# Tensor-engine selection of the expert weights: loading the packed expert codes, forming the register-addressed weight operands, and their use in the expert matmuls

A Trainium2 kernel in raw Bass, reviewed for correctness before it was run.

## The reference

~~~python
import numpy as np
import jax
import jax.numpy as jnp
def _softmax(x, axis=-1):
    return jax.nn.softmax(x, axis=axis)
def _gelu(x):
    return jax.nn.gelu(x, approximate=True)
def _silu(x):
    return jax.nn.silu(x)
def _sigmoid(x):
    return jax.nn.sigmoid(x)
def _layernorm(x, axis=-1, eps=1e-05):
    m = jnp.mean(x, axis=axis, keepdims=True)
    v = jnp.var(x, axis=axis, keepdims=True)
    return (x - m) / jnp.sqrt(v + eps)
def _scatter_add(tgt, idx, src, axis=0):
    return tgt.at[idx].add(src)
def _segment_sum(src, seg, n):
    return jax.ops.segment_sum(src, seg, n)
kernel_name = 'mk_conv_attn_hybrid_d2_conv_nchw256_r4_57004c'
def setup_inputs(seed: int=0):
    np.random.seed(seed)
    _w = jnp.asarray
    def _rec_inputs():
        import jax
        import jax.numpy as jnp
        _gk = jax.random.key(seed)
        x = -0.0002023 + 1 * jax.random.normal(jax.random.fold_in(_gk, 1), (8, 64, 56, 56), jnp.float32)
        return x
    x = _rec_inputs()
    def _L0_conv_setup():
        import jax, jax.numpy as jnp
        import numpy as np
        KH, KW = (3, 3)
        PAD = 1
        STRIDE = 1
        IN_CH, OUT_CH = (64, 64)
        SPARSITY = 0.9
        key = jax.random.key(seed)
        kx, kw, km = jax.random.split(key, 3)
        x = jax.random.normal(kx, (8, IN_CH, 56, 56), dtype=jnp.float32)
        in_feats = IN_CH * KH * KW
        w_dense = jax.random.normal(kw, (OUT_CH, in_feats), dtype=jnp.float32) * 0.05
        mask = (jax.random.uniform(km, (OUT_CH, in_feats)) > SPARSITY).astype(jnp.float32)
        weight = w_dense * mask
        return {'x': x, 'weight': weight}
    _L0_conv_all = _L0_conv_setup()
    _L0_conv_in = {k: v for k, v in _L0_conv_all.items() if k in ('weight',)}
    del _L0_conv_all
    def _L1_attn_setup():
        import jax, jax.numpy as jnp
        import numpy as np
        B, S, D = (4, 1024, 64)
        key = jax.random.key(seed)
        ks = jax.random.split(key, 7)
        s = 1.0 / np.sqrt(D)
        return {'x': jax.random.normal(ks[0], (B, S, D), dtype=jnp.float32), 'Wq': jax.random.normal(ks[1], (D, D), dtype=jnp.float32) * s, 'bq': jax.random.normal(ks[2], (D,), dtype=jnp.float32) * s, 'Wk': jax.random.normal(ks[3], (D, D), dtype=jnp.float32) * s, 'bk': jax.random.normal(ks[4], (D,), dtype=jnp.float32) * s, 'Wv': jax.random.normal(ks[5], (D, D), dtype=jnp.float32) * s, 'bv': jax.random.normal(ks[6], (D,), dtype=jnp.float32) * s}
    _L1_attn_all = _L1_attn_setup()
    _L1_attn_in = {k: v for k, v in _L1_attn_all.items() if k in ('Wq', 'bq', 'Wk', 'bk', 'Wv', 'bv')}
    del _L1_attn_all
    def _L1_ffn_setup():
        import jax, jax.numpy as jnp
        import numpy as np
        D_MODEL = 64
        N_EXPERTS = 16
        HIDDEN = 128
        SCALE = 0.02
        key = jax.random.key(seed)
        ks = jax.random.split(key, 5)
        x = jax.random.normal(ks[0], (4, 2048, D_MODEL), dtype=jnp.float32)
        gate_w = jax.random.normal(ks[1], (D_MODEL, N_EXPERTS), dtype=jnp.float32) * SCALE
        gate_b = jnp.zeros((N_EXPERTS,), dtype=jnp.float32)
        w1 = jax.random.normal(ks[2], (N_EXPERTS, D_MODEL, HIDDEN), dtype=jnp.float32) * SCALE
        w2 = jax.random.normal(ks[3], (N_EXPERTS, D_MODEL, HIDDEN), dtype=jnp.float32) * SCALE
        w3 = jax.random.normal(ks[4], (N_EXPERTS, HIDDEN, D_MODEL), dtype=jnp.float32) * SCALE
        return {'x': x, 'gate_w': gate_w, 'gate_b': gate_b, 'w1': w1, 'w2': w2, 'w3': w3}
    _L1_ffn_all = _L1_ffn_setup()
    _L1_ffn_in = {k: v for k, v in _L1_ffn_all.items() if k in ('gate_w', 'gate_b', 'w1', 'w2', 'w3')}
    del _L1_ffn_all
    return {'x': x, 'L0_conv_weight': _L0_conv_in['weight'], 'L1_attn_Wq': _L1_attn_in['Wq'], 'L1_attn_bq': _L1_attn_in['bq'], 'L1_attn_Wk': _L1_attn_in['Wk'], 'L1_attn_bk': _L1_attn_in['bk'], 'L1_attn_Wv': _L1_attn_in['Wv'], 'L1_attn_bv': _L1_attn_in['bv'], 'L1_ffn_gate_w': _L1_ffn_in['gate_w'], 'L1_ffn_gate_b': _L1_ffn_in['gate_b'], 'L1_ffn_w1': _L1_ffn_in['w1'], 'L1_ffn_w2': _L1_ffn_in['w2'], 'L1_ffn_w3': _L1_ffn_in['w3']}
def reference(x, L0_conv_weight, L1_attn_Wq, L1_attn_bq, L1_attn_Wk, L1_attn_bk, L1_attn_Wv, L1_attn_bv, L1_ffn_gate_w, L1_ffn_gate_b, L1_ffn_w1, L1_ffn_w2, L1_ffn_w3):
    import jax
    import jax.numpy as jnp
    def _L0_conv_ref(x, weight):
        import jax, jax.numpy as jnp
        import numpy as np
        KH, KW = (3, 3)
        PAD = 1
        STRIDE = 1
        IN_CH, OUT_CH = (64, 64)
        SPARSITY = 0.9
        patches = jax.lax.conv_general_dilated_patches(x, filter_shape=(KH, KW), window_strides=(STRIDE, STRIDE), padding=((PAD, PAD), (PAD, PAD)))
        B, F, Ho, Wo = patches.shape
        out = jnp.einsum('of,bfp->bop', weight, patches.reshape(B, F, Ho * Wo))
        return out.reshape(B, weight.shape[0], Ho, Wo)
    def _L1_attn_ref(x, Wq, bq, Wk, bk, Wv, bv):
        import jax, jax.numpy as jnp
        import numpy as np
        B, S, D = (4, 1024, 64)
        q = jnp.einsum('bsd,ed->bse', x, Wq) + bq
        k = jnp.einsum('bsd,ed->bse', x, Wk) + bk
        v = jnp.einsum('bsd,ed->bse', x, Wv) + bv
        scale = 1.0 / jnp.sqrt(jnp.float32(x.shape[-1]))
        scores = jnp.einsum('bqd,bkd->bqk', q, k) * scale
        attn = jax.nn.softmax(scores, axis=-1)
        return jnp.einsum('bqk,bkd->bqd', attn, v)
    def _L1_ffn_ref(x, gate_w, gate_b, w1, w2, w3):
        import jax, jax.numpy as jnp
        import numpy as np
        D_MODEL = 64
        N_EXPERTS = 16
        HIDDEN = 128
        SCALE = 0.02
        n_experts = w1.shape[0]
        logits = jnp.einsum('bsd,de->bse', x, gate_w) + gate_b
        probs = jax.nn.softmax(logits, axis=-1)
        top_probs, top_idx = jax.lax.top_k(probs, 2)
        top_probs = top_probs / jnp.sum(top_probs, axis=-1, keepdims=True)
        dispatch = jnp.sum(jax.nn.one_hot(top_idx, n_experts, dtype=x.dtype) * top_probs[..., None], axis=-2)
        h1 = jnp.einsum('bsd,edh->bseh', x, w1)
        h2 = jnp.einsum('bsd,edh->bseh', x, w2)
        hidden = jax.nn.silu(h1) * h2
        expert_out = jnp.einsum('bseh,eho->bseo', hidden, w3)
        return jnp.einsum('bseo,bse->bso', expert_out, dispatch)
    def _gn(v, G=32, eps=1e-05):
        B_, C_, H_, W_ = v.shape
        g = v.reshape(B_, G, C_ // G, H_, W_)
        m = jnp.mean(g, axis=(2, 3, 4), keepdims=True)
        s = jnp.var(g, axis=(2, 3, 4), keepdims=True)
        return ((g - m) / jnp.sqrt(s + eps)).reshape(v.shape)
    def _ln_c(v, eps=1e-06):
        m = jnp.mean(v, axis=1, keepdims=True)
        s = jnp.var(v, axis=1, keepdims=True)
        return (v - m) / jnp.sqrt(s + eps)
    def _ln_t(v, eps=1e-05):
        m = jnp.mean(v, axis=-1, keepdims=True)
        s = jnp.var(v, axis=-1, keepdims=True)
        return (v - m) / jnp.sqrt(s + eps)
    def _to_tokens(v):
        B_, C_, H_, W_ = v.shape
        return v.reshape(B_, C_, H_ * W_).transpose(0, 2, 1)
    def _from_tokens(t, like):
        B_, C_, H_, W_ = like.shape
        return t.transpose(0, 2, 1).reshape(B_, C_, H_, W_)
    x = x + _L0_conv_ref(_gn(x), L0_conv_weight)
    t = _to_tokens(x)
    t = t + _L1_attn_ref(_ln_t(t), L1_attn_Wq, L1_attn_bq, L1_attn_Wk, L1_attn_bk, L1_attn_Wv, L1_attn_bv)
    t = t + _L1_ffn_ref(_ln_t(t), L1_ffn_gate_w, L1_ffn_gate_b, L1_ffn_w1, L1_ffn_w2, L1_ffn_w3)
    x = _from_tokens(t, x)
    return x
_drawn_inputs = setup_inputs
def setup_inputs(seed=0):
    import zlib
    import numpy as np
    out = dict(_drawn_inputs(seed))
    spreads = {'L1_ffn_gate_b': (0.0, 0.8)}
    factors = {'L1_attn_bq': 3.664,
     'L1_attn_bk': 8.0,
     'L1_ffn_gate_w': 8.0,
     'L1_ffn_w1': 8.0,
     'L1_ffn_w2': 8.0,
     'L1_ffn_w3': 8.0}
    for name, (base, spread) in spreads.items():
        noise = np.random.default_rng([zlib.crc32(name.encode()), seed]).standard_normal(out[name].shape)
        drawn = base * np.exp(spread * noise) if base else spread * noise
        out[name] = jnp.asarray(drawn.astype(out[name].dtype))
    for name, factor in factors.items():
        out[name] = (out[name] * factor).astype(out[name].dtype)
    return out
~~~

## The kernel before

This version passed the check below.

Parts that the change does not touch are left out, as marked.

~~~python
import concourse.bass as bass
from concourse import mybir
from contextlib import ExitStack
f32 = mybir.dt.float32
f32r = mybir.dt.float32r
i32 = mybir.dt.int32
u32 = mybir.dt.uint32
ALU = mybir.AluOpType
ACT = mybir.ActivationFunctionType
AX = mybir.AxisListType
BATCHES, CHANNELS, SIDE = 8, 64, 56
TOKENS = SIDE * SIDE
ROWS = 8
CHUNK = ROWS * SIDE
CHUNKS = TOKENS // CHUNK
ALL = BATCHES * CHUNKS
TILE = 112
PER = CHUNK // TILE
TILES = TOKENS // TILE
PAD = SIDE + 2
TAPS = 9
KERNEL = 3
EXPERTS, HIDDEN, TOP = 16, 128, 2
SLOTS = 128
SORTED_MOST = TOP * TOKENS // SLOTS + EXPERTS - 1
SLICE = -(-SORTED_MOST // CHUNKS)
PAIRS = SLICE // 2
SORTED_TILES = SLICE * CHUNKS
DIGIT = EXPERTS.bit_length() - 1
FX_PARTS = ((0, 3), (3, PAIRS))
FIRST_PART = 4
# ... lines 32 to 42 left out
LONE_PAIRS = 4
GROUPS = [Group(image, 0, CHUNKS, 0, PAIRS) for image in range(BATCHES - 1)]
GROUPS.append(Group(BATCHES - 1, 0, FIRST_PART, 0, LONE_PAIRS))
GROUPS.append(Group(BATCHES - 1, FIRST_PART, CHUNKS - FIRST_PART, 2 * GROUPS[-1].pairs, LONE_PAIRS))
GROUP_SLICES = [(g, k, pairs) for g, group in enumerate(GROUPS) for k, pairs in enumerate(group.slices)]
SLICES = len(GROUP_SLICES)
SLICES_BEFORE = [sum(len(group.slices) for group in GROUPS[:g]) for g in range(len(GROUPS) + 1)]
LONE, DOUBLE = SLICES_BEFORE[BATCHES - 1], SLICES_BEFORE[BATCHES - 2]
SORTED_ROOM = [max(group.tile + 2 * group.pairs for group in GROUPS if group.image % 2 == p) for p in range(2)]
# ... lines 52 to 54 left out
def fx_buffer(e):
    return (e - DOUBLE) % 2 if e >= DOUBLE else 0
def fx_loads(e, part):
    return sum(1 for k in range(e + 1) if fx_buffer(k) == fx_buffer(e) and GROUP_SLICES[k][2] > FX_PARTS[part][0])
OCOLS = CHANNELS + 1
XN2S = CHUNKS + 1
GN_EPS, LN_EPS = 1e-5, 1e-5
ONE = 1
ROWS_MOVED = 16 * TOP * PER
assert SLICE % 2 == 0 and TOKENS % CHUNK == 0
LAG = {"pre": -CHUNKS, "post": 1, "experts": CHUNKS + 4}
SCATTERED_TO = (0, 0, 9, 19, PER * CHUNKS)
COMBINES = {4: ((1, 0),), 5: ((0, 1), (1, 2)), 6: ((0, 3), (1, 4)), 8: ((0, 5), (1, 6))}
COMBINES_LAST = {4: ((1, 0),), 5: ((0, 1), (1, 2)), 6: ((0, 3), (1, 4)), 7: ((0, 5),), 8: ((0, 6),)}
GATHERS = {4: (0, 1), 5: (2, 3), 6: (4, 5), 7: (6,)}
NORM2_AT, NORM1_AT, RSTD_AT = 7, 11, 14
MOVES_AT = {4: (13, 16, 19, 22), 8: (1, 4, 8, 12, 15, 17, 19, 21), 9: (1, 4, 8, 11, 13, 15, 17, 19, 21),
            10: (0, 2, 4, 8, 12, 14, 16, 18, 20, 22)}
MOVES_AT_STORED = (4, 8, 12, 14, 16, 18, 20, 22)
COMBINE_AT, COMBINED_AT = (0, 18, 21), (2, 21, 23)
LATE = ALL + 5
LATE_CHUNK = ALL - 2 * CHUNKS
TURN = LONE + LAG["experts"]
EXPERTS_END = SLICES + LAG["experts"]
CODES_AT = {CHUNKS * (g + 1) + 3: g for g in range(BATCHES - 1)}
CODES_AT.update({GROUPS[-2].routed_at + 1: BATCHES - 1, TURN: BATCHES})
SCATTERS_LAST = {GROUPS[-2].routed_at + 1: (0, 1), GROUPS[-2].routed_at + 2: (2, 3), ALL: (4, 5, 6)}
LAST = LATE + 2 * CHUNKS - 1
STEPS = [(0, "pre", "normed"), (1, "pre", "conv"), (2, "pre", "convolved"), (3, "pre", "tokens"),
# ... lines 84 to 88 left out
EXPERT_STEPS = sorted(
    (3 + 4 * g + at, order, name, g) for g in range(PAIRS) for at, order, name in
    ((0, 1, "fx"), (1, 3, "hidden"), (2, 4, "gated"), (4, 0, "turn"), (min(6, 21 - 4 * g), 5, "down")))
QUERIES, QUERIES_LOW = 4, 3
TOKS = CHUNKS + 2
KEYS = slice(1, CHANNELS)
MAX_TO, MAX_TO_FEW = 22, 21
ASK_AT = 7
GROUP = 4
Z_AFTER = 2
PROBS = 7
KEY_TILES = -(-TOKENS // 128)
COMBINE_AT_LAST, COMBINED_AT_LAST = (KEY_TILES, KEY_TILES + 3), (KEY_TILES + 2, KEY_TILES + 5)
GIVING = TILES - KEY_TILES
OWN = PER - GIVING
GIVEN = 128 - TILE
FILLED = GIVING * TILE // GIVEN
LAST_GROUP = KEY_TILES // GROUP * GROUP - GROUP
assert 0 < GIVING < PER and FILLED <= KEY_TILES - OWN
WIDE = 128
FULL = CHUNK // WIDE
BOTH = FULL * CHUNKS
# ... lines 111 to 139 left out
class At:
# ... lines 141 to 152 left out
    def index(self, stage):
        return min(max(self.n - LAG[stage], 0), SLICES if stage == "experts" else ALL)
    def active(self, stage):
        if stage == "stats":
            return 0 <= self.u + 2 < BATCHES
# ... lines 158 to 204 left out
    def batch(self, stage):
        return GROUPS[self.group()].image if stage == "experts" else (self.n - LAG[stage]) // CHUNKS
    def group(self):
        return GROUP_SLICES[self.index("experts")][0]
    def slice_tile(self):
        return GROUPS[self.group()].tile + GROUP_SLICES[self.index("experts")][1] * 2 * GROUPS[self.group()].size
    def pair_count(self):
        return GROUP_SLICES[self.index("experts")][2]
    def pairs_before(self):
        return sum(pairs for _, _, pairs in GROUP_SLICES[:self.index("experts")])
    def chunk(self, stage):
        if stage == "experts":
            return GROUP_SLICES[self.index("experts")][1]
# ... lines 218 to 239 left out
FIRST = At(-2, CHUNKS - 1)
LEADS = [At(-1, c) for c in range(CHUNKS)]
ZEROS_AT = (1, 2, 3, 4)
ZEROS = [(p, c) for p in range(2) for c in range(-(-SORTED_ROOM[p] // SLICE))]
def build(nc, x, conv_w, wq, bq, wk, bk, wv, bv, gate_w, gate_b, w1, w2, w3, out):
    def scratch(name, shape):
        return nc.dram_tensor(name, shape, f32, kind="Internal").ap()
# ... lines 247 to 252 left out
    with ctx:
        def sb(name, shape, dt=f32):
            return ctx.enter_context(nc.sbuf_tensor(name, shape, dt))
        def pb(name, shape, dt=f32):
            return ctx.enter_context(nc.psum_tensor(name, shape, dt))
# ... lines 258 to 353 left out
        started = ctx.enter_context(nc.semaphore("started"))
# ... lines 355 to 366 left out
        s = {n: ctx.enter_context(nc.semaphore(n)) for n in names}
# ... lines 368 to 391 left out
        def _(sp):
# ... lines 393 to 407 left out
            def load_halo(b, c, count):
# ... lines 409 to 416 left out
                for half in range(2):
                    sp.dma_start(x_now[64 * half:64 * half + 64, count % 2, :],
                                 x_v[b, :, half_of(c, half)]).then_inc(s[f"xh_in{count % 2}"], 16)
            def load_slice(at, part):
                nxt = At(*divmod(at.n + 1, CHUNKS))
                if not nxt.active("experts"):
# ... lines 423 to 428 left out
                if part == 0:
                    for parity in range(2):
                        wait_apart(sp, s[f"scattered{parity}"], moved(GROUPS[nxt.group()].end, parity))
                if e > DOUBLE:
                    wait_apart(sp, s["s_done"], ONE + (BATCHES - 1) * CHUNKS * KEY_TILES)
                    if e > DOUBLE + 1:
                        wait_apart(sp, s["fx_t_done"], ONE + at.pairs_before())
                elif at.active("experts"):
                    wait_apart(sp, s["fx_t_done"], ONE + at.pairs_before() + min(last, at.pair_count()))
                sp.dma_start(fx_of[fx_buffer(e)][:, 2 * first:2 * last, :, :],
                             sorted_x[b % 2][bass.ds((nxt.slice_tile() + 2 * first) * SLOTS, 2 * (last - first) * SLOTS)]
                             .rearrange("(t p) (a c) -> p t a c", p=SLOTS, a=2))\
                    .then_inc(s[("fx_a_in", "fx_b_in", "fx2_a_in", "fx2_b_in")[2 * fx_buffer(e) + part]], 16)
            def load_stats(at):
                n = at.n + 2 * CHUNKS
                if n > CHUNKS:
                    wait_apart(sp, s["stats_done"], ONE + n)
                for half in range(2):
                    sp.dma_start(x_st[64 * half:64 * half + 64, :], x_v[at.u + 2, :, half_of(at.c, half)])\
                        .then_inc(s["x_st_in"], 16)
            def load_expert_weights(pair):
                wait_apart(sp, s["w12_ready"], ONE + pair)
                for half in range(2):
                    for m, w in enumerate((w1, w2)):
                        sp.dma_start((th, up)[m][64 * half:64 * half + 64],
                                     w[bass.ds(pair * 2, 2)].rearrange("e c h -> c e h")).then_inc(s["w12_in"], 16)
            def give(at):
                wait_apart(sp, s["xn_ready"], ONE + at.index("pre") + 1)
# ... lines 457 to 459 left out
            def store_experts(at):
                for mine in at.stores():
                    e, b, many = mine.index("experts"), mine.batch("experts"), 2 * mine.pair_count()
                    wait_apart(sp, s["fy_ready"], ONE + mine.pairs_before() + mine.pair_count())
                    if b >= 2:
                        for parity in range(2):
# ... lines 466 to 471 left out
            def body(at, following=None):
                if at.active("stats"):
                    load_stats(at)
                for _, k in at.combines():
# ... lines 476 to 479 left out
                    sp.dma_start(tc[k % 2][:].rearrange("p a c -> p (a c)"),
                                 kept[bass.ds(k, 1)].rearrange("a p c -> (a p) c")).then_inc(s[f"tc_in{k % 2}"], 16)
                if at.active("post"):
                    r = at.index("post")
# ... lines 484 to 516 left out
            sp.wait_ge(s["stats_done"], ONE + CHUNKS)
            sp.dma_start(w3s[:], w3.rearrange("e h c -> h e c")).then_inc(s["w3_in"], 16)
            for at, nxt in zip(LEADS, LEADS[1:] + [At(0, 0)]):
                after = At(*divmod(nxt.n + 1, CHUNKS))
# ... lines 521 to 529 left out
        def _(pool):
# ... lines 531 to 600 left out
            def gather(k, j):
# ... lines 602 to 605 left out
                for m in range(TOP):
                    g.indirect_dma_start(
                        out=got[k % 2][m][:, j, :], out_offset=None, in_=sorted_y[b % 2][0:GROUPS[group_of(k)].room * SLOTS],
                        in_offset=bass.IndirectOffsetOnAxis(ap=slot[:, b % 4, m, tile:tile + 1], axis=0)).then_inc(s[f"gathered{k % 2}"], 16)
            def gather_waits(k, b):
                for parity in range(2):
# ... lines 612 to 658 left out
        def _(act):
# ... lines 660 to 696 left out
            def combined(k):
# ... lines 698 to 700 left out
                if k >= LATE_CHUNK:
                    wait_apart(act, s["out_ready"], ONE + k + 1)
                    act.dma_start(out_v[k // CHUNKS, :, cols(k % CHUNKS)], out_s[:]).then_inc(s["stored"], 16)
                    if k + 2 < ALL:
                        wait_apart(act, s["c_ready"], ONE + k + 1)
                        act.dma_start(tc[k % 2][:].rearrange("p a c -> p (a c)"),
                                      kept[bass.ds(k + 2, 1)].rearrange("a p c -> (a p) c")).then_inc(s[f"tc_in{k % 2}"], 16)
            def expert(at, name, pair):
                f = at.pairs_before() + pair
                if name == "fx":
# ... lines 711 to 718 left out
                elif name == "turn":
                    act.wait_ge(s["ht_done"], ONE + f + 1)
                    act.wait_ge(s["y_done"], ONE + f)
                    a.activation(hidT[:], (ps_x if at.beside else ps_m[0])[:, 0:2 * SLOTS], ACT.Copy).then_inc(s["ht_ready"], 1)
                elif name == "down":
                    act.wait_ge(s["y_done"], ONE + f + 1)
                    if pair == 0:
                        act.wait_ge(s[f"fy_out{at.index('experts') % 2}"], ONE + at.index("experts") // 2 * 16)
                    a.activation(fy[at.index("experts") % 2][:, 2 * pair:2 * pair + 2, :],
                                 (ps_z if at.beside else ps_m[1])[:, 0:2 * CHANNELS].rearrange("p (t c) -> p t c", c=CHANNELS),
# ... lines 729 to 775 left out
        def _(dve):
            v = nc.vector
            dve.wait_ge(started, 1)
            def last_of_image(event):
                return lambda at: event(at.u + 2) if at.static and at.c == CHUNKS - 1 else None
            def expert_weights(pair):
                dve.wait_ge(s["w12_in"], ONE + (pair + 1) * 4 * 16)
                for m, raw in enumerate((th, up)):
                    hi, lo = [part[:, bass.ds(pair * 2, 2), m * HIDDEN:(m + 1) * HIDDEN] for part in w12]
                    v.tensor_copy(hi, raw[:]).then_inc(s["w12_link"], 1)
                    dve.wait_ge(s["w12_link"], ONE + pair * 2 + m + 1)
                    last = v.tensor_tensor(lo, raw[:], hi.bitcast(f32), ALU.subtract)
                last.then_inc(s["w12_ready"], 1)
                dve.wait_ge(s["w12_ready"], ONE + pair + 1)
            def centre(link, source, ln_c, ln_s):
                link(v.tensor_reduce(ln_s[:, 0, :], source, AX.X, ALU.add))
# ... lines 792 to 798 left out
            def stats(at):
# ... lines 800 to 804 left out
                else:
                    dve.wait_ge(s["x_st_in"], ONE + (n - CHUNKS + 1) * 32)
                    v.bn_stats(gn_stats[:, bass.ds(at.c, 1), :].rearrange("p a b -> p (a b)"), x_st[:]).then_inc(s["stats_done"], 1)
                if not (at.static and at.c == CHUNKS - 1):
                    return
# ... lines 810 to 876 left out
            def max_total(n):
                dve.wait_ge(s["max_red"], ONE + passes_before(n + 1))
                dve.wait_ge(s["shiftT_done"], ONE + n)
                if n % CHUNKS % 2:
                    v.tensor_reduce(max_neg[:, FULL + 1:], max_part[n % 2][:, 0:FULL, :], AX.X, ALU.max, negate=True).then_inc(s["maxneg_ready"], 1)
                elif n % CHUNKS < CHUNKS - 1:
                    v.tensor_reduce(max_neg[:, 0:FULL + 1], max_part[n % 2][:], AX.X, ALU.max, negate=True).then_inc(s["maxneg_ready"], 1)
                else:
                    last = slice(0, CHUNK - FULL * WIDE)
                    v.tensor_reduce(max_neg[last, FULL:FULL + 1], max_part[n % 2][last, FULL:FULL + 1, :], AX.X, ALU.max, negate=True)
                    v.tensor_reduce(max_neg[:, 0:FULL], max_part[n % 2][:, 0:FULL, :], AX.X, ALU.max, negate=True).then_inc(s["maxneg_ready"], 1)
            def attended(at):
                r = at.index("post")
# ... lines 890 to 917 left out
            def logits(at):
# ... lines 919 to 927 left out
                link(last, True)
            def picked(at):
                link = Link(dve, s["r_link"], at.index("post") * 4 + 1)
                for j in range(PER):
# ... lines 932 to 942 left out
            def gates_of(at):
                r, b, here = at.index("post"), at.batch("post"), tiles(at.chunk("post"))
                link = Link(dve, s["gates_link"], r * 2)
                dve.wait_ge(s["gate_e_ready"], ONE + r + 1)
# ... lines 947 to 954 left out
            def route_pick(b):
                group = GROUPS[b]
                dve.wait_ge(s["gate_ready"], ONE + group.end)
                v.tensor_tensor(by_expert(b, picks), pick1[:, :, group.part], pick2[:, :, group.part], ALU.add)\
                    .then_inc(s["picks_ready"], 1)
            def route_total(b, link):
# ... lines 961 to 982 left out
            def route_slot(b, link, m):
                here = GROUPS[b].part
                link(v.tensor_tensor(by_expert(b, picks), (pick1, pick2)[m][:, :, here], by_expert(b, upto), ALU.mult))
                link(v.tensor_reduce(slot_f[:, m, here], by_expert(b, picks).rearrange("p e t -> p t e"), AX.X, ALU.add))
            def route_slots(b, link):
                group = GROUPS[b]
                to, found = slot[:, group.image % 4, :, group.part], slot_f[:, :, group.part]
                last = v.tensor_scalar(to, found, float(group.tile * SLOTS), None, ALU.add) if group.tile else v.tensor_copy(to, found)
                last.then_inc(s["slots_ready"], 1)
                dve.wait_ge(s["slots_ready"], ONE + b + 1)
            def route_experts(b, link, part):
                share = SORTED_TILES // 5
                these = slice(part * share, (part + 1) * share)
                ended = flat3(picks)[:, 0:share * EXPERTS].rearrange("p (j e) -> p j e", e=EXPERTS)
                link(v.tensor_tensor(ended, run_end[:].unsqueeze(1).to_broadcast([TILE, share, EXPERTS]),
                                     tile_f[:, these].unsqueeze(2).to_broadcast([TILE, share, EXPERTS]), ALU.is_le))
                link(v.tensor_reduce(tile_expert_f[:, these], ended, AX.X, ALU.add))
                if part == 4:
                    link(v.tensor_scalar(tile_expert_f[:], tile_expert_f[:], float(EXPERTS - 1), None, ALU.min))
                    size = 2 * GROUPS[b].size
                    link(v.tensor_tensor(digits[:, :, 0:size], tile_expert_f[:, 0:CHUNKS * size].rearrange("p (a b) -> p a b", b=size),
                                         digit[:, 0:size].unsqueeze(1).to_broadcast([TILE, CHUNKS, size]), ALU.mult))
                    for m, (first, last) in enumerate(FX_PARTS):
                        one = v.tensor_reduce(code_f[:, :, m], digits[:, :, 2 * first:min(2 * last, size)], AX.X, ALU.add)
                    link(one)
                    v.tensor_copy(codes[:, b % 4, :, :], code_f[:]).then_inc(s["experts_ready"], 1)
            def expert(at, name, pair):
                f = at.pairs_before() + pair
                if name == "gated":
                    dve.wait_ge(s["th_ready"], ONE + f + 1)
                    both = (ps_x if at.beside else ps_s[f % 2])[:].rearrange("p (t m h) -> p t m h", t=2, m=2)
                    v.scalar_tensor_tensor(out=up[:], in0=th[:], scalar=1.0, in1=both[:, :, 0, :],
                                           op0=ALU.add, op1=ALU.mult).then_inc(s["f_link"], 1)
# ... lines 1016 to 1031 left out
            events = {"normed": border, "convolved": conv, "norm1a": norm1a, "norm1b": norm1b,
                      "apply1": apply1, "residual": attended, "norm2a": norm2a, "norm2b": norm2b, "apply2": apply2,
                      "logits": logits, "picked": picked, "compared": compared,
                      "gates": gates_of,
                      "stats": stats, "deviation": last_of_image(deviation), "scale": last_of_image(scale)}
            def body(at):
                b, coded = at.routes, CODES_AT.get(at.n)
                routes = b is not None
                codes_at = {4: 0, 5: 1, 9: 2, 13: 3, 17: 4} if coded is not None else {}
                maxima_at = max_passes(at) if at.ahead else ()
                codes_link = Link(dve, s["rt_link"], (coded or 0) * 25 + 12)
                link = Link(dve, s["rt_link"], (b or 0) * 25)
                experts = expert_steps(at)
                for i in range(at.steps()):
                    for n, m in maxima_at[i] if at.ahead else ():
                        reduces(n, (m,))
                    for step, stage, name in STEPS:
                        if step == i and name in events and at.active(stage):
                            events[name](at)
                    for place, k in at.combines():
                        if i == at.combine_at(place):
                            combine(k)
                    for step, name, mine, pair in experts:
                        if step == i:
                            expert(mine, name, pair)
                    if i in codes_at:
                        route_experts(coded, codes_link, codes_at[i])
# ... lines 1059 to 1077 left out
                    if routes and i == 24:
                        route_slots(b, link)
                assert not routes or link.count == 12, link.count
            stats(FIRST)
            deviation(0)
# ... lines 1083 to 1129 left out
        def _(pe):
# ... lines 1131 to 1133 left out
            def maxima(n, u, which):
                for m in which:
# ... lines 1136 to 1148 left out
                    for first, last, keys in keys_of(u % 2, kb):
                        done = t.matmul(ps_m[before % 2][0:here.stop - here.start, first:last],
                                        q_a[:].rearrange("p a c -> p (a c)")[:, here], keys, start=True, stop=True)
                    done.then_inc(s["max_done"], 1)
            def shift(n):
                pe.wait_ge(s["maxneg_ready"], ONE + n + 1)
                part = CHUNK - FULL * WIDE
                full = [(j, slice(0, WIDE)) for j in range(FULL)]
                tiles = [(FULL, slice(WIDE - part, WIDE))] + [(FULL + 1 + j, here) for j, here in full] if n % CHUNKS % 2 \
                    else full + [(FULL, slice(0, part))]
                first = 0
                for j, here in tiles:
# ... lines 1161 to 1164 left out
            def scores(at, i):
# ... lines 1166 to 1172 left out
                keys, high, low = slice(i * 128, (i + 1) * 128), q_a[:, at.c % QUERIES, :], q_b[:, at.n % QUERIES_LOW, :]
                t.matmul(ps_s[t_of % 2][:, 0:CHUNK], k_a[p][:, keys], high, start=True, stop=False)
                t.matmul(ps_s[t_of % 2][:, 0:CHUNK], k_a[p][:, keys], low, start=False, stop=True).then_inc(s["s_done"], 1)
            def weigh(n, u, first, many=2):
                if first == 0:
# ... lines 1178 to 1222 left out
            def queries(n, u, c):
                bank_y.take(("q_ready", n + 1))
                pe.wait_ge(s["k_ready"], ONE + n + 1)
                for first, last, keys in keys_of(u % 2, c):
                    t.matmul(ps_y[:, first:last], qk_hi[:], keys, start=True, stop=False)
                    done = t.matmul(ps_y[:, first:last], qk_lo[:], keys, start=False, stop=True)
                done.then_inc(s["q_done"], 1)
            def attended(at):
# ... lines 1231 to 1233 left out
                for j in range(PER):
                    last = t.matmul(ps_y[0:TILE, j * OCOLS:(j + 1) * OCOLS], z_s[:, j * TILE:(j + 1) * TILE], w_out[:],
                                    start=True, stop=True)
                last.then_inc(s["outp_done"], 1)
            def turned2(at):
                r = at.index("post")
                bank_y.take(("r_t_ready", r + 1))
                wait_apart(pe, s["r_xn_ready"], ONE + r + 1)
                for j in range(PER):
                    last = t.transpose(ps_y[:, j * TILE:(j + 1) * TILE], xn2[:, r % XN2S * PER + j, :, :].bitcast(f32).rearrange("p a c -> p (a c)"), ident[0:TILE, 0:TILE])
                last.then_inc(s["r_t_done"], 1)
            def gate(at):
                r = at.index("post")
                bank_y.take(("logit_used", r + 1))
                for j in range(PER):
                    last = t.matmul(ps_y[0:TILE, j * EXPERTS:(j + 1) * EXPERTS], xn2T[:, j * TILE:(j + 1) * TILE],
                                    gate_s[:], start=True, stop=True)
                last.then_inc(s["logit_done"], 1)
            def combined(k):
                bank_y.take(("out_ready", k + 1))
                wait_apart(pe, s["c_ready"], ONE + k + 1)
                for j in range(PER):
                    last = t.transpose(ps_y[:, j * TILE:(j + 1) * TILE], t_out[:, j, :], ident[0:TILE, 0:TILE])
                last.then_inc(s["c_t_done"], 1)
            def mean(at):
                if at.static and at.c == CHUNKS - 1:
                    b = at.u + 2
                    bank_y.take(("gn_var_ready", b + 1))
                    pe.wait_ge(s["gn_mean_ready"], ONE + b + 1)
                    t.matmul(ps_y[:, 0:1], pair_mean[:], gn_mv[:, 0:1], start=True, stop=True).then_inc(s["gn_mean_done"], 1)
            def variance(at):
                if at.static and at.c == CHUNKS - 1:
                    b = at.u + 2
                    pe.wait_ge(s["gn_dev_ready"], ONE + b + 1)
                    t.matmul(ps_y[:, 1:2], pair_mean[:], gn_e[:], start=True, stop=True).then_inc(s["gn_var_done"], 1)
            def routed(b, weights):
                many = EXPERTS * GROUPS[b].tiles
                return t.matmul(ps_y[0:TILE, 0:many], weights[:], picks[:].rearrange("p e t -> p (e t)")[:, 0:many], start=True, stop=True)
            def route_total(b):
                bank_y.take(("total_ready", b + 1))
                pe.wait_ge(s["picks_ready"], ONE + b + 1)
                routed(b, ones).then_inc(s["total_done"], 1)
            def route_rank(b):
                bank_y.take(("rank_ready", b + 1))
                routed(b, before).then_inc(s["rank_done"], 1)
            picked = {}
            def expert(at, name, pair):
                f = at.pairs_before() + pair
                if name == "fx":
                    e = at.index("experts")
                    fx_in = (("fx_a_in", "fx_b_in"), ("fx2_a_in", "fx2_b_in"))[fx_buffer(e)]
                    for part in range(2):
                        if pair == FX_PARTS[part][0]:
                            pe.wait_ge(s[fx_in[part]], ONE + fx_loads(e, part) * 16)
                    if pair == 0:
                        pe.wait_ge(s["w3_in"], ONE + 16)
                        pe.wait_ge(s["experts_ready"], ONE + at.group() + 1)
                    bank_z.take(("fxT_ready", f + 1))
                    for j in range(2):
                        last = t.transpose(ps_z[:, j * SLOTS:(j + 1) * SLOTS],
                                           fx_of[fx_buffer(e)][:, 2 * pair + j, :, :].rearrange("p a b -> p (a b)"), ident[:])
                    last.then_inc(s["fx_t_done"], 1)
                    for part, (first, last) in enumerate(FX_PARTS):
                        if pair == first:
                            code = pe.value_load(
                                codes[0:1, at.group() % 4, bass.ds(at.chunk("experts"), 1), part:part + 1]
                                .rearrange("p a b -> p (a b)"), min_val=0, max_val=EXPERTS ** (2 * (last - first)) - 1)
                            for j in range(2 * (last - first)):
                                picked[2 * (f - pair + first) + j] = (code >> (j * DIGIT)) & (EXPERTS - 1)
                elif name == "hidden":
                    (bank_x if at.beside else bank_h[f % 2]).take(("hid_ready", f + 1))
                    pe.wait_ge(s["fxT_ready"], ONE + f + 1)
                    for j in range(2):
                        for part in range(2):
                            last = t.matmul((ps_x if at.beside else ps_s[f % 2])[:, j * 2 * HIDDEN:(j + 1) * 2 * HIDDEN], fxT[:, j * SLOTS:(j + 1) * SLOTS],
                                            w12[part][:, bass.ds(picked[2 * f + j], 1), :].rearrange("p a b -> p (a b)"),
                                            start=(part == 0), stop=(part == 1))
                    last.then_inc(s["h_done"], 1)
                elif name == "turn":
                    (bank_x if at.beside else bank_turn).take(("ht_ready", f + 1))
                    pe.wait_ge(s["hid_ready"], ONE + f + 1)
                    for j in range(2):
                        last = t.transpose((ps_x if at.beside else ps_m[0])[:, j * SLOTS:(j + 1) * SLOTS], hid[:, j, :],
                                           ident[:])
                    last.then_inc(s["ht_done"], 1)
                elif name == "down":
                    (bank_z if at.beside else bank_down).take(("fy_ready", f + 1))
                    pe.wait_ge(s["ht_ready"], ONE + f + 1)
                    for j in range(2):
                        last = t.matmul((ps_z if at.beside else ps_m[1])[:, j * CHANNELS:(j + 1) * CHANNELS], hidT[:, j * SLOTS:(j + 1) * SLOTS],
                                        w3s[:, bass.ds(picked[2 * f + j], 1), :].rearrange("p a b -> p (a b)"),
                                        start=True, stop=True)
                    last.then_inc(s["y_done"], 1)
            events = {"conv": conv, "tokens": tokens, "turned": turned,
                      "attended": attended, "turned2": turned2, "gate": gate, "mean": mean,
                      "variance": variance}
            def body(at):
                pre, post = (at.index(n) for n in ("pre", "post"))
                if at.n <= ALL:
                    bank_x.readers = [("ht_ready", at.pairs_before())]
                    bank_z.readers = [("fy_ready", at.pairs_before()), ("xconv_ready", pre)]
                if at.n == ALL:
                    for bank in bank_h:
                        bank.readers = [("p_ready", ALL * KEY_TILES)]
                    for bank in (bank_turn, bank_down):
                        bank.readers = [("max_red", passes_before(ALL))]
                bank_y.readers = [] if at.attends and at.c else \
                    [("k_ready", pre), ("logit_used", post), ("out_ready", at.combined_before()),
                     ("rank_ready", sum(group.routed_at < at.n for group in GROUPS)),
                     ("gn_var_ready", min(max(at.u + 2, 0), BATCHES))]
                routes = at.routes is not None
                maxima_at = max_passes(at) if at.ahead else ()
                experts = expert_steps(at)
                for i in range(at.steps()):
                    if at.attends:
                        scores(at, i)
                    now = maxima_at[i] if at.ahead else ()
                    for n, m in now[0:1]:
                        maxima(n, n // CHUNKS, (m,))
                    first = i - 1 - GROUP
                    if i % 2 == 1 and 0 <= first < LAST_GROUP and at.attends:
                        weigh(at.n, at.u, first)
                    if i == 1 and at.active("post"):
                        weigh(at.index("post"), at.batch("post"), LAST_GROUP)
                    for n, m in now[1:]:
                        maxima(n, n // CHUNKS, (m,))
                    if i == at.ask_at and at.asks:
                        queries(at.n + 2, *divmod(at.n + 2, CHUNKS))
                    for step, stage, name in STEPS:
                        if step == i and name in events and at.active(stage):
                            events[name](at)
                    for place, k in at.combines():
                        if i == at.combined_at(place):
                            combined(k)
                    for step, name, mine, pair in experts:
                        if step == i:
                            expert(mine, name, pair)
                    if i == at.max_to + 1 and at.ahead:
                        bank_y.take()
                        shift(at.n + 1)
                    if routes and i == 19:
                        route_total(at.routes)
                    if routes and i == 20:
                        route_rank(at.routes)
            mean(FIRST)
            variance(FIRST)
            bank_y.take()
            twice = tok[0:CHANNELS].rearrange("p t c -> p (t c)")
            pe.wait_ge(s["aug_ready"], ONE + 1)
            t.matmul(ps_y[:, 0:128], wq_a[:].rearrange("p a c -> p (a c)"), wk_a[:].rearrange("p a c -> p (a c)"),
                     start=True, stop=True)
            t.transpose(ps_y[:, 128:128 + CHANNELS], wv_a[:].rearrange("p a c -> p (a c)"), ident[0:CHANNELS, 0:CHANNELS])\
                .then_inc(s["qk_prod_done"], 1)
            pe.wait_ge(s["w_twice"], ONE + 1)
            for m in range(6):
                last = t.transpose(ps_x[:, m * CHANNELS:(m + 1) * CHANNELS], twice[:, m * 128:(m + 1) * 128],
                                   ident[0:CHANNELS, 0:CHANNELS])
            last.then_inc(s["wt_done"], 1)
            pe.wait_ge(s["wt_ready"], ONE + 1)
            pe.wait_ge(s["qk_ready"], ONE + 1)
            for place in range(CHUNKS + 1):
                block = range(PER * (place - 2), PER * (place - 1)) if place >= 2 else ()
                maxima(0, 0, block[0:3])
                if place < CHUNKS:
                    conv(LEADS[place])
                if place >= 1:
                    turned(LEADS[place - 1])
                if place < CHUNKS:
                    tokens(LEADS[place])
                if place in (1, 2):
# ... lines 1404 to 1411 left out
def max_passes(at):
    mine = [(at.n + 1, m) for m in range(early(at.n + 1), passes(at.n + 1))]
    many, ahead = len(mine), early(at.n + 2)
    if at.c == 0 or at.routes is not None:
        counts = 5 * [2] + (many - 10) * [1] + ahead * [1]
    elif many <= at.max_to - 1:
        counts = many * [1] + ahead * [1]
    else:
        twice = many - at.max_to
        counts = [1, 1] + twice * [2] + (many - 2 - 2 * twice) * [1] + [ahead // 4, (ahead + 2) // 3 - ahead // 4, ahead // 2]
    mine += [(at.n + 2, m) for m in range(ahead)]
    assert sum(counts) == len(mine) and len(counts) <= KEY_TILES, (at.n, counts, len(mine))
    at_step = [0]
    for many in counts + (KEY_TILES - len(counts)) * [0]:
        at_step.append(at_step[-1] + many)
    return [mine[first:last] for first, last in zip(at_step, at_step[1:])]
INPUTS = ["x", "L0_conv_weight", "L1_attn_Wq", "L1_attn_bq", "L1_attn_Wk", "L1_attn_bk", "L1_attn_Wv", "L1_attn_bv",
          "L1_ffn_gate_w", "L1_ffn_gate_b", "L1_ffn_w1", "L1_ffn_w2", "L1_ffn_w3"]
def kernel(**inputs):
# ... lines 1431 to 1435 left out
    for name in INPUTS:
        a = np.ascontiguousarray(inputs[name])
        arrays[f"in_{name}"] = a
        args.append(nc.dram_tensor(f"in_{name}", a.shape, mybir.dt.from_np(a.dtype), kind="ExternalInput").ap())
    args.append(nc.dram_tensor("out_x", (BATCHES, CHANNELS, SIDE, SIDE), f32, kind="ExternalOutput").ap())
# ... lines 1441 to 1443 left out
~~~

## The change

The expert matmuls pick their weight slices with offsets derived from a packed code held in a tensor-engine register. This version forms those offsets ahead of use. Where the experts run beside attention, each pair's two sets of three weight operands are lowered at odd steps between the score and maxima matmuls, so the register arithmetic no longer sits directly in front of the "hidden" and "down" matmuls. Elsewhere they are formed right after the pair's "fx" transposes, and the later stages reuse the stored operands.

~~~diff
--- before.py
+++ after.py
@@ -1275,9 +1275,24 @@
                 routed(b, ones).then_inc(s["total_done"], 1)
             def route_rank(b):
                 bank_y.take(("rank_ready", b + 1))
                 routed(b, before).then_inc(s["rank_done"], 1)
-            picked = {}
+            codes_of, weights = {}, {}
+            def weights_of(at, pair, j):
+                e = at.index("experts")
+                part = int(pair >= FX_PARTS[1][0])
+                first, last = FX_PARTS[part]
+                if pair == first and j == 0:
+                    if part == 0:
+                        pe.wait_ge(s["experts_ready"], ONE + at.group() + 1)
+                    codes_of[e, part] = pe.value_load(
+                        codes[0:1, at.group() % 4, bass.ds(at.chunk("experts"), 1), part:part + 1]
+                        .rearrange("p a b -> p (a b)"), min_val=0, max_val=EXPERTS ** (2 * (last - first)) - 1)
+                expert_of = bass.ds((codes_of[e, part] >> ((2 * (pair - first) + j) * DIGIT)) & (EXPERTS - 1), 1)
+                mine = [w[:, expert_of, :].rearrange("p a b -> p (a b)") for w in (w12[0], w12[1], w3s)]
+                for w in mine:
+                    pe.lower_ap_or_imm(w)
+                weights[at.pairs_before() + pair, j] = mine
             def expert(at, name, pair):
                 f = at.pairs_before() + pair
                 if name == "fx":
                     e = at.index("experts")
@@ -1286,29 +1301,23 @@
                         if pair == FX_PARTS[part][0]:
                             pe.wait_ge(s[fx_in[part]], ONE + fx_loads(e, part) * 16)
                     if pair == 0:
                         pe.wait_ge(s["w3_in"], ONE + 16)
-                        pe.wait_ge(s["experts_ready"], ONE + at.group() + 1)
                     bank_z.take(("fxT_ready", f + 1))
                     for j in range(2):
                         last = t.transpose(ps_z[:, j * SLOTS:(j + 1) * SLOTS],
                                            fx_of[fx_buffer(e)][:, 2 * pair + j, :, :].rearrange("p a b -> p (a b)"), ident[:])
                     last.then_inc(s["fx_t_done"], 1)
-                    for part, (first, last) in enumerate(FX_PARTS):
-                        if pair == first:
-                            code = pe.value_load(
-                                codes[0:1, at.group() % 4, bass.ds(at.chunk("experts"), 1), part:part + 1]
-                                .rearrange("p a b -> p (a b)"), min_val=0, max_val=EXPERTS ** (2 * (last - first)) - 1)
-                            for j in range(2 * (last - first)):
-                                picked[2 * (f - pair + first) + j] = (code >> (j * DIGIT)) & (EXPERTS - 1)
+                    if not at.beside:
+                        for j in range(2):
+                            weights_of(at, pair, j)
                 elif name == "hidden":
                     (bank_x if at.beside else bank_h[f % 2]).take(("hid_ready", f + 1))
                     pe.wait_ge(s["fxT_ready"], ONE + f + 1)
                     for j in range(2):
                         for part in range(2):
                             last = t.matmul((ps_x if at.beside else ps_s[f % 2])[:, j * 2 * HIDDEN:(j + 1) * 2 * HIDDEN], fxT[:, j * SLOTS:(j + 1) * SLOTS],
-                                            w12[part][:, bass.ds(picked[2 * f + j], 1), :].rearrange("p a b -> p (a b)"),
-                                            start=(part == 0), stop=(part == 1))
+                                            weights[f, j][part], start=(part == 0), stop=(part == 1))
                     last.then_inc(s["h_done"], 1)
                 elif name == "turn":
                     (bank_x if at.beside else bank_turn).take(("ht_ready", f + 1))
                     pe.wait_ge(s["hid_ready"], ONE + f + 1)
@@ -1320,10 +1329,9 @@
                     (bank_z if at.beside else bank_down).take(("fy_ready", f + 1))
                     pe.wait_ge(s["ht_ready"], ONE + f + 1)
                     for j in range(2):
                         last = t.matmul((ps_z if at.beside else ps_m[1])[:, j * CHANNELS:(j + 1) * CHANNELS], hidT[:, j * SLOTS:(j + 1) * SLOTS],
-                                        w3s[:, bass.ds(picked[2 * f + j], 1), :].rearrange("p a b -> p (a b)"),
-                                        start=True, stop=True)
+                                        weights[f, j][2], start=True, stop=True)
                     last.then_inc(s["y_done"], 1)
             events = {"conv": conv, "tokens": tokens, "turned": turned,
                       "attended": attended, "turned2": turned2, "gate": gate, "mean": mean,
                       "variance": variance}
@@ -1354,8 +1362,10 @@
                     if i % 2 == 1 and 0 <= first < LAST_GROUP and at.attends:
                         weigh(at.n, at.u, first)
                     if i == 1 and at.active("post"):
                         weigh(at.index("post"), at.batch("post"), LAST_GROUP)
+                    if i % 2 == 1 and at.beside and at.active("experts") and i // 4 < at.pair_count():
+                        weights_of(at, i // 4, i % 4 // 2)
                     for n, m in now[1:]:
                         maxima(n, n // CHUNKS, (m,))
                     if i == at.ask_at and at.asks:
                         queries(at.n + 2, *divmod(at.n + 2, CHUNKS))
~~~

## The check

The check is the build for the chip, then a run in the instruction-level simulator with its race detector on. The run must end, and the outputs must be finite and agree with the reference within bounds. The ways it can end:

A. it passes
B. a data race: two accesses to the same memory (SBUF, PSUM or DRAM) that nothing orders, a PSUM bank conflict among them
C. a semaphore race: a wait that different increments can meet, or an increment or clear that is not ordered with a wait and can change what the wait sees
D. deadlock or hang: instructions wait on each other for ever, whether the build finds the cycle, the simulator stops, or the run times out
E. NaN or inf turns up in an output or on the way
F. wrong values: finite, but they differ from the reference by more than the check allows
G. a read of memory that was never written or still holds another tile's data, or an access out of bounds
H. the build refuses the kernel: no space, an operand or instruction that the hardware rules do not allow, or a check of the builder such as low-precision accumulation
I. the chip stops the program with an error

## The review, before the run

The change touches only the tensor engine's program. It adds no buffer, PSUM bank, semaphore or increment. The risks are a weight operand that is missing or late at its use, a moved wait, the reads of `codes`, and registers.

**Operand ready before use, beside attention.**
- `EXPERT_STEPS` places "fx" of pair g at step 3+4g, "hidden" at 4+4g, and "down" at 3+4g+min(6, 21-4g).
- The new call `weights_of(at, i // 4, i % 4 // 2)` runs on odd i. Pair g gets j=0 at 1+4g and j=1 at 3+4g.
- For g=4 those are steps 17 and 19, with "hidden" at 20 and "down" at 24.
- The guard `i // 4 < at.pair_count()` stops after i=19 when there are five pairs. The body has `KEY_TILES` = 25 steps in the attention phase.
- Both sides use the key `at.pairs_before() + pair`. A missing key would be a Python error at build; none is visible.

**Operand ready before use, elsewhere.** "fx" calls `weights_of` for both j with its own `at`, the `mine` of the step. "hidden" and "down" follow for the same f. The code is loaded at pair 0 and pair 3 and kept under `(e, part)`, so slices in flight together do not overwrite each other's entry.

**Digits.** The old table stored digit j of a part under `2 * (f - pair + first) + j`. The new shift is `(2 * (pair - first) + j) * DIGIT`. For pair 4, j=1, both give digit 3 and shift 12. The bounds 2^24-1 and 2^16-1 and the mask `EXPERTS - 1` are unchanged. Four-pair groups use only pair 3 of part 1, whose digits the Vector engine fills up to `size`.

**`experts_ready`, beside.**
- The wait moves from step 3 to step 1 of each slice's body.
- The codes of group g are finished at step 17 of n = 7(g+1)+3. With `LAG["experts"]` = 11, and assuming seven slices per full group, the first slice starts at n = 7(g+1)+4.
- The increment therefore lies in the previous body. No Vector work up to that point should need tensor work from the next body, so no cycle appears.
- The target `ONE + at.group() + 1` is unchanged.

**`experts_ready`, elsewhere.** The wait now follows the "fx" transposes. Those read `fx_of`, ordered by the `fx_in` wait, and write `ps_z`, ordered by `bank_z.take`. Neither needs the codes. The wait still precedes the code load and every expert-weight matmul, so any ordering of `w12` through the Vector engine's earlier work is kept. This only relaxes order, so it cannot add a deadlock.

**`codes`.** The Vector engine writes slot `b % 4` and the tensor engine reads it after the wait. Reads come at the same place or two steps earlier than before. Reuse of the slot is four groups later, so its ordering is no weaker. Part 1 has no wait of its own, but part 0's wait precedes it in program order, as before.

**PSUM, flags and dtypes.** Banks, `take` calls and start/stop flags are the same. The operands are the same slices of `w12[0]`, `w12[1]` and `w3s`. `w3_in` is still waited for in "fx" pair 0, ahead of "down". The numerics are identical.

**Registers: the place that deserves the least trust.**
- `pe.lower_ap_or_imm(w)` emits the arithmetic early and relies on the later matmul reusing or recomputing the value.
- Operands live from step 1+4g to 9+4g. About two and a half pairs of six offsets are live, near 15 registers, plus up to two code values. That is longer than before and could press the register allocator.
- Staleness looks unlikely. Each `value_load` gives a fresh value, and the previous version already kept codes from different loads live together. A recomputation would use the same retained code.

Closed: the local name `weights` does not disturb `routed(b, weights)`, where it is a parameter. The visible uses of the removed `picked` are all replaced.

Chances: A 87%, B 2%, C 1%, D 2%, E 0.5%, F 3%, G 1%, H 3%, I 0.5%.

Forecast: A

## The result

The version passed the check. It also gave the right result on a Trainium2 chip.

## Why

The version passed the check and was right on a Trainium2 chip. No run with a part left out is shown, so the slips below are not run.

**Each pair gets the right digits.** With the printed constants `PAIRS` is 5, `DIGIT` is 4 and `FX_PARTS` is ((0, 3), (3, 5)). Part 0 packs six digits into 24 bits and part 1 packs four into 16. The shift is `(2 * (pair - first) + j) * DIGIT`, so pair 3 starts at bit 0 of the second code and pair 4, j=1, sits at bit 12. Writing `2 * pair + j` instead would shift pair 3 by 24 bits in a 16-bit code. Pair 3 would then get expert 0 whatever its code says: finite but wrong values.

**Operands exist before the matmuls take them.** Beside attention, `weights_of(at, i // 4, i % 4 // 2)` runs on odd steps, so pair g gets j=0 at step 1+4g and j=1 at 3+4g. `EXPERT_STEPS` puts "hidden" at 4+4g. "down" comes at 9+4g, or at 24 for g=4, inside the 25 steps of `KEY_TILES`. Two steps later for j=1 would leave `weights[f, 1]` missing at "hidden", and building the program would raise a Python error. Outside attention the same "fx" call that does the transposes forms both sets of three operands.

**Forming an address early reads no weight.** `pe.lower_ap_or_imm(w)` is called on a slice of `w12` or `w3s`. The bytes are still read by the matmuls in "hidden" and "down". So step 1 may come before `pe.wait_ge(s["w3_in"], ONE + 16)` in "fx" at step 3.

**The code is read after it is written.** `pe.wait_ge(s["experts_ready"], ONE + at.group() + 1)` now stands directly before the part 0 load. Part 1's load follows it in the same queue. The Vector engine raises the semaphore with its copy into `codes[:, b % 4, :, :]`. Dropping the wait in the move would have removed the wait that names that copy; the printed part does not show whether another chain of waits would still order the two.

**The earlier wait can be met.** In code order, the Vector engine's increment for group g, for g from 0 to 6, is at step 17 of body 7(g+1)+3, by `CODES_AT` and `codes_at`. With seven slices per full group, the tensor engine's first wait for it is at step 1 of body 7(g+1)+4. Moving from step 3 to step 1 could hang only if the Vector engine, up to that step 17, needed, directly or through another engine, tensor work lying after the new wait. The run ended, so it does not.

**Saved values keep their own source.** `codes_of[e, part]` and `weights[at.pairs_before() + pair, j]` are keyed by slice and by running pair number. Operands of different slices therefore cannot overwrite each other in the Python tables. A key of `pair` alone would need every use of a pair's operands to be built before the next slice forms its own for that pair.

The evidence does not settle whether the matmul reuses the registers that the early lowering filled or computes them again; either gives the same offset. It also does not show how near the register allocator came to its limit, or whether the version became faster.

## On a chip

The SBUF page of the Trainium skill says the alignment of a start address held in a register is checked neither by the ISA assert nor by the compiler back end, so the alignment of register-addressed weight slices rests on the arithmetic alone. Here the code bounds it: the mask `EXPERTS - 1` keeps the index within 16 experts, and each expert starts a whole number of 4-byte elements along the row. The chip run gave the right result, which closes this for the inputs that were run; what it did to the run time is not shown.

## The review in hindsight

The forecast was right. What decided it was the step-by-step placing of the new calls (1+4g and 3+4g, against "hidden" at 4+4g), together with the digit check that compared the old index with the new shift. The wait was also followed to both of its new places, and beside attention its producer was counted one body earlier.

One count was loose: "About two and a half pairs of six offsets are live, near 15 registers". The two `w12` operands of a digit are last used in "hidden" at 4+4g; only the `w3s` operand lasts to "down" at 9+4g (24 for g=4). Counted to last use, the peak beside attention is eight: two from pair g and six from pair g+1, around step 8+4g. Whether the allocator frees at last use is not shown; 15 is the count if all six of a pair are held until its "down". It raised the doubt about registers without changing the forecast.

## What to carry to other kernels

When address arithmetic is hoisted away from its use, list for every trip the step that forms the operand and the step that consumes it, on each path of the schedule, and check that the key it is stored under names one trip only. Separate forming an address from reading the bytes: the data waits must stand before the reading instruction, while the wait for the index must stand before the index load, wherever that load moves. When a wait moves earlier, place its producer in code order and ask whether the producer needs anything that now lies behind the wait. Count register lifetimes to each operand's own last use, and check whether the allocator frees there.
